# Startup and tail rework of the first block: split and later X loads, the first x split moved to the Scalar engine, modulation matmuls and first-norm transposes placed in other PSUM banks

A Trainium2 kernel in raw Bass, reviewed for correctness before it was run.

## The reference

~~~python
import numpy as np
import jax
import jax.numpy as jnp
def _softmax(x, axis=-1):
    return jax.nn.softmax(x, axis=axis)
def _gelu(x):
    return jax.nn.gelu(x, approximate=True)
def _silu(x):
    return jax.nn.silu(x)
def _sigmoid(x):
    return jax.nn.sigmoid(x)
def _layernorm(x, axis=-1, eps=1e-05):
    m = jnp.mean(x, axis=axis, keepdims=True)
    v = jnp.var(x, axis=axis, keepdims=True)
    return (x - m) / jnp.sqrt(v + eps)
def _scatter_add(tgt, idx, src, axis=0):
    return tgt.at[idx].add(src)
def _segment_sum(src, seg, n):
    return jax.ops.segment_sum(src, seg, n)
kernel_name = 'mk_cond_resid_d2_seqx_r8_5bebac'
def setup_inputs(seed: int=0):
    np.random.seed(seed)
    _w = jnp.asarray
    def _rec_inputs():
        import jax
        import jax.numpy as jnp
        _rk = jax.random.key(seed)
        x = 7.22e-05 + 1 * jax.random.normal(jax.random.fold_in(_rk, 1), (16, 128, 256), jnp.float32)
        _lenS = 128 - jax.random.randint(jax.random.fold_in(_rk, 7), (16,), 0, max(1, 128 // 4) + 1, jnp.int32)
        _lenS2 = 128 - jax.random.randint(jax.random.fold_in(_rk, 8), (16,), 0, max(1, 128 // 4) + 1, jnp.int32)
        cond_2048 = jax.random.bernoulli(jax.random.fold_in(_rk, 11), 0.5063, (16, 256)).astype(jnp.float32)
        return (x, cond_2048)
    x, cond_2048 = _rec_inputs()
    def _L0_cond_setup():
        import jax, jax.numpy as jnp
        import numpy as np
        NH = 8
        NEG = -1e+30
        key = jax.random.key(seed)
        k1, k2, k3, k4 = jax.random.split(key, 4)
        B, D, T = (4, 128, 256)
        x = jax.random.normal(k1, (B, D, T), dtype=jnp.float32)
        mask = jax.random.randint(k2, (B, T), 0, 2).astype(jnp.float32)
        lim = float(np.sqrt(6.0 / (D + D)))
        Wq = jax.random.uniform(k3, (D, D), dtype=jnp.float32, minval=-lim, maxval=lim)
        Wo = jax.random.uniform(k4, (D, D), dtype=jnp.float32, minval=-lim, maxval=lim)
        return {'x': x, 'mask': mask, 'Wq': Wq, 'Wo': Wo}
    _L0_cond_all = _L0_cond_setup()
    _L0_cond_in = {k: v for k, v in _L0_cond_all.items() if k in ('Wq', 'Wo')}
    del _L0_cond_all
    def _L1_cond_setup():
        import jax, jax.numpy as jnp
        import numpy as np
        DIM = 256
        H = 16
        DH = 128
        INNER = H * DH
        MLP = 4 * DIM
        B, T = (2, 256)
        EPS = 1e-06
        def _ln(x):
            mu = jnp.mean(x, axis=-1, keepdims=True)
            var = jnp.var(x, axis=-1, keepdims=True)
            return (x - mu) * jax.lax.rsqrt(var + EPS)
        key = jax.random.key(seed)
        ks = jax.random.split(key, 12)
        s = 0.02
        return {'x': jax.random.normal(ks[0], (B, T, DIM), jnp.float32), 'timestep_embed': jax.random.normal(ks[1], (B, DIM), jnp.float32), 'ada_w': jax.random.normal(ks[2], (DIM, 6 * DIM), jnp.float32) * s, 'ada_b': jnp.zeros((6 * DIM,), jnp.float32), 'qkv_w': jax.random.normal(ks[3], (DIM, 3 * INNER), jnp.float32) * s, 'qkv_b': jnp.zeros((3 * INNER,), jnp.float32), 'out_w': jax.random.normal(ks[4], (INNER, DIM), jnp.float32) * s, 'out_b': jnp.zeros((DIM,), jnp.float32), 'ffn_w1': jax.random.normal(ks[5], (DIM, MLP), jnp.float32) * s, 'ffn_b1': jnp.zeros((MLP,), jnp.float32), 'ffn_w2': jax.random.normal(ks[6], (MLP, DIM), jnp.float32) * s, 'ffn_b2': jnp.zeros((DIM,), jnp.float32)}
    _L1_cond_all = _L1_cond_setup()
    _L1_cond_in = {k: v for k, v in _L1_cond_all.items() if k in ('ada_w', 'ada_b', 'qkv_w', 'qkv_b', 'out_w', 'out_b', 'ffn_w1', 'ffn_b1', 'ffn_w2', 'ffn_b2')}
    del _L1_cond_all
    return {'x': x, 'cond_2048': cond_2048, 'L0_cond_Wq': _L0_cond_in['Wq'], 'L0_cond_Wo': _L0_cond_in['Wo'], 'L1_cond_ada_w': _L1_cond_in['ada_w'], 'L1_cond_ada_b': _L1_cond_in['ada_b'], 'L1_cond_qkv_w': _L1_cond_in['qkv_w'], 'L1_cond_qkv_b': _L1_cond_in['qkv_b'], 'L1_cond_out_w': _L1_cond_in['out_w'], 'L1_cond_out_b': _L1_cond_in['out_b'], 'L1_cond_ffn_w1': _L1_cond_in['ffn_w1'], 'L1_cond_ffn_b1': _L1_cond_in['ffn_b1'], 'L1_cond_ffn_w2': _L1_cond_in['ffn_w2'], 'L1_cond_ffn_b2': _L1_cond_in['ffn_b2']}
def reference(x, cond_2048, L0_cond_Wq, L0_cond_Wo, L1_cond_ada_w, L1_cond_ada_b, L1_cond_qkv_w, L1_cond_qkv_b, L1_cond_out_w, L1_cond_out_b, L1_cond_ffn_w1, L1_cond_ffn_b1, L1_cond_ffn_w2, L1_cond_ffn_b2):
    import jax
    import jax.numpy as jnp
    def _L0_cond_ref(x, mask, Wq, Wo):
        import jax, jax.numpy as jnp
        import numpy as np
        NH = 8
        NEG = -1e+30
        B, D, T = x.shape
        dk = D // NH
        scale = 1.0 / jnp.sqrt(jnp.asarray(dk, x.dtype))
        xt = jnp.transpose(x, (0, 2, 1))
        q = xt @ Wq.T
        qh = q.reshape(B, T, NH, dk).transpose(0, 2, 1, 3)
        scores = scale * jnp.einsum('bhqd,bhkd->bhqk', qh, qh)
        cmask = mask[:, None, None, :]
        rmask = mask[:, None, :, None]
        logits = (scores * cmask + (1.0 - cmask) * NEG) * rmask
        attn = jax.nn.softmax(logits, axis=-1)
        ctx = jnp.einsum('bhqk,bhkd->bhqd', attn, qh)
        ctx = ctx.transpose(0, 2, 1, 3).reshape(B, T, D)
        out = ctx @ Wo.T
        return jnp.transpose(out, (0, 2, 1))
    def _L1_cond_ref(x, timestep_embed, ada_w, ada_b, qkv_w, qkv_b, out_w, out_b, ffn_w1, ffn_b1, ffn_w2, ffn_b2):
        import jax, jax.numpy as jnp
        import numpy as np
        DIM = 256
        H = 16
        DH = 128
        INNER = H * DH
        MLP = 4 * DIM
        B, T = (2, 256)
        EPS = 1e-06
        def _ln(x):
            mu = jnp.mean(x, axis=-1, keepdims=True)
            var = jnp.var(x, axis=-1, keepdims=True)
            return (x - mu) * jax.lax.rsqrt(var + EPS)
        Bc, Tc, D = x.shape
        ada = (timestep_embed @ ada_w + ada_b)[:, None, :]
        shift1, scale1, gate1, shift2, scale2, gate2 = jnp.split(ada, 6, axis=-1)
        x1 = _ln(x) * (1.0 + scale1) + shift1
        qkv = (x1 @ qkv_w + qkv_b).reshape(Bc, Tc, 3, H, DH)
        q, k, v = (qkv[:, :, 0], qkv[:, :, 1], qkv[:, :, 2])
        scale = DH ** (-0.5)
        attn = jnp.einsum('bthd,bshd->bhts', q, k) * scale
        attn = jax.nn.softmax(attn, axis=-1)
        attn_out = jnp.einsum('bhts,bshd->bthd', attn, v).reshape(Bc, Tc, INNER)
        attn_out = attn_out @ out_w + out_b
        x = x + gate1 * attn_out
        x2 = _ln(x) * (1.0 + scale2) + shift2
        h = jax.nn.gelu(x2 @ ffn_w1 + ffn_b1, approximate=False)
        x = x + gate2 * (h @ ffn_w2 + ffn_b2)
        return x
    x = x + _L0_cond_ref(x, cond_2048, L0_cond_Wq, L0_cond_Wo)
    x = x + _L1_cond_ref(x, cond_2048, L1_cond_ada_w, L1_cond_ada_b, L1_cond_qkv_w, L1_cond_qkv_b, L1_cond_out_w, L1_cond_out_b, L1_cond_ffn_w1, L1_cond_ffn_b1, L1_cond_ffn_w2, L1_cond_ffn_b2)
    return x
_drawn_inputs = setup_inputs
def setup_inputs(seed=0):
    import zlib
    import numpy as np
    out = dict(_drawn_inputs(seed))
    spreads = {'L1_cond_ada_b': (0.0, 0.765),
     'L1_cond_qkv_b': (0.0, 0.709),
     'L1_cond_out_b': (0.0, 0.709),
     'L1_cond_ffn_b1': (0.0, 0.8),
     'L1_cond_ffn_b2': (0.0, 0.68)}
    factors = {'L1_cond_qkv_w': 6.023,
     'L1_cond_out_w': 3.813,
     'L1_cond_ffn_w1': 4.302,
     'L1_cond_ffn_w2': 3.969}
    for name, (base, spread) in spreads.items():
        noise = np.random.default_rng([zlib.crc32(name.encode()), seed]).standard_normal(out[name].shape)
        drawn = base * np.exp(spread * noise) if base else spread * noise
        out[name] = jnp.asarray(drawn.astype(out[name].dtype))
    for name, factor in factors.items():
        out[name] = (out[name] * factor).astype(out[name].dtype)
    return out
~~~

## The kernel before

This version passed the check below.

Parts that the change does not touch are left out, as marked.

~~~python
from contextlib import ExitStack
import concourse.bass as bass
from concourse import mybir
ALU = mybir.AluOpType
ACT = mybir.ActivationFunctionType
F32 = mybir.dt.float32
F32R = mybir.dt.float32r
I32 = mybir.dt.int32
AX_X = mybir.AxisListType.X
P = 128
B, T, DIM = 16, 128, 256
NH, DK = 8, 16
UNITS = B // 2 * 4
NEG = -1e30
H, DH = 16, 128
KT = DIM // P
INNER = H * DH
MLP = 4 * DIM
MC = MLP // P
GB = 4
NG = B // GB
GT = GB * T
HP = 32
ROWS_ONE = 48
BIASES = 12 + KT + MC + KT + 3 * H
EPS = 1e-6
QKV_COLS = KT * 3 * INNER
CHUNK = 1024
SC = DH ** -0.5
FFN_BLOCKS = [i * INNER for i in range(4)]
X2_COL = 4 * INNER
LINKS = 12
C_AQ, C_AK, C_BH, C_RA, C_RB, C_CA, C_CB, C_ID = 0, 1, 2, 3, 4, 5, 6, 8
def wait(eng, sem, value):
    if not isinstance(value, int) or value > 0:
        eng.wait_ge(sem, value)
def build(nc, x, cond, Wq, Wo, ada_w, ada_b, qkv_w, qkv_b, out_w, out_b, ffn_w1, ffn_b1, ffn_w2, ffn_b2, consts, out):
    top = ExitStack()
    def sem(name):
        return top.enter_context(nc.semaphore(name))
    def sb(ctx, name, shape, dt=F32):
        return ctx.enter_context(nc.sbuf_tensor(name, shape, dt))
    with top:
        X = sb(top, "X", [P, B, DIM])
# ... lines 45 to 55 left out
        psum = [top.enter_context(nc.psum_tensor(f"bank{i}", [P, 512], F32)) for i in range(2)]
        psum.append(top.enter_context(nc.psum_tensor("pair", [P, 2, 512], F32)))
        ring = top.enter_context(nc.psum_tensor("ring", [P, 4, 512], F32))
# ... lines 59 to 64 left out
        kept = nc.dram_tensor("kept", (B, T, DIM), F32).ap()
# ... lines 66 to 72 left out
class Norm:
    def __init__(self, sem, sb, ctx, tag):
        self.sums = sb(ctx, f"sums_{tag}", [P, GB])
        self.mean = sb(ctx, f"mean_{tag}", [P, GB])
# ... lines 77 to 83 left out
        self.linked = sem(f"linked_{tag}")
def transposed(nc, ident, xn, half, bank):
    for k in range(KT):
        for b in range(2):
# ... lines 88 to 105 left out
def deviations(dve, norm, g):
# ... lines 107 to 113 left out
    for i in range(3):
        dve.tensor_tensor(norm.work[:, :], norm.rst[:, :], norm.rst[:, :], ALU.mult).then_inc(norm.linked, 1)
        wait(dve, norm.linked, g * LINKS + 4 + 3 * i)
        dve.tensor_tensor(norm.work[:, :], norm.work[:, :], norm.half[:, :], ALU.mult).then_inc(norm.linked, 1)
        wait(dve, norm.linked, g * LINKS + 5 + 3 * i)
        dve.scalar_tensor_tensor(norm.rst[:, :], norm.work[:, :], 1.5, norm.rst[:, :], ALU.add,
# ... lines 120 to 126 left out
def first_block(nc, sem, sb, x, cond, Wq, Wo, ada_w, ada_b, qkv_w, qkv_b, out_b, ffn_b1, ffn_b2,
                consts, X, w_hi, w_lo, cst, ada, gb1, gb2, bias, qkvb, qb_s, adab, ob, b2, ident, psum, ring,
                norm1, dve_n1, pe_n1):
    NGR = UNITS // 4
    LAST = 4 * (NGR - 1) + 8
    SPLIT0 = 2
    LQ, LG = 10 * 16, 3 * 16
    vbank, tbank = psum[0], psum[1]
    O = psum[2]
    with ExitStack() as ctx:
# ... lines 137 to 148 left out
        QS = sb(ctx, "QS", [P, 2, 4, 512], F32R)
        KS = sb(ctx, "KS", [P, 2, 4, 512], F32R)
        mx = sb(ctx, "mx", [P, 4, 2], F32R)
        pt = sb(ctx, "pt", [P, 2, 2, 2, 512])
        V = sb(ctx, "V", [P, 2, 4, NH, HP])
# ... lines 154 to 158 left out
        ctxT = late[:, 1536:2048]
        x0h, x0l, ws_h, ws_l, one_h, zero, h0, mbr = (
            w_hi[:, 6144 + 512 * i:6144 + 512 * (i + 1)] for i in range(8))
        x0m = pt[:, 1, 1, 1, :]
        wqo = pt[:, 1, 0, 0, 0:2 * P].rearrange("p (i n) -> p i n", i=2)
        cnd = pt[0:B, 1, 0, 1, 0:DIM]
        cols = sb(ctx, "cols", [P, 3])
        flat = stage[:, :, :].rearrange("p a n -> p (a n)")
        bias_rows = flat[0:BIASES, 6 * DIM:6 * DIM + P]
        aw = [[flat[:, 0:6 * DIM]], [V[:, 0, :, :, :].rearrange("p k h d -> p (k h d)"), xm[:, :]]]
        l_cst, l_small, l_wq, l_w, l_x0, l_x1, l_x2, l_x, l_ada = (sem(n) for n in (
            "l_cst", "l_small", "l_wq", "l_w", "l_x0", "l_x1", "l_x2", "l_x", "l_ada"))
        dve_zero, pe_wq, act_ws, dve_ws, dve_x0, act_mbr, pe_st, act_h, dve_st = (sem(n) for n in (
            "dve_zero", "pe_wq", "act_ws", "dve_ws", "dve_x0", "act_mbr", "pe_st", "act_h", "dve_st"))
        l_mb = [sem("l_mb0"), sem("l_mb1")]
        l_q = [sem("l_q0"), sem("l_q1")]
        l_qd = [sem("l_qd0"), sem("l_qd1")]
        l_nb, pool_nb = sem("l_nb"), sem("pool_nb")
        qd = nc.dram_tensor("qd", (2, NH, 3, DK, 512), F32).ap()
        rowd = nc.dram_tensor("rowd", (2, B, DIM), F32).ap()
        l_st = [sem("l_st0"), sem("l_st1")]
        act_set, dve_set, set_done, pool_set, pe_wT, pe_ada, ada_done = (sem(n) for n in (
            "act_set", "dve_set", "set_done", "pool_set", "pe_wT", "pe_ada", "ada_done"))
        pool_m, pool_x, pe_q, act_q1, dve_ql, pe_v, act_v = (sem(n) for n in (
# ... lines 183 to 187 left out
        CHUNKS = QKV_COLS // CHUNK
        def normal(b):
            return mb[:, b // 2, b % 2 * DIM:(b % 2 + 1) * DIM]
        def adaw(k, m):
            i, c = divmod(m, 8 if k else 12)
            return aw[k][i][:, c * P:(c + 1) * P]
# ... lines 194 to 198 left out
        with nc.Block() as block:
            @block.sync
            def _(sp):
                def mask(g):
                    wait(sp, pool_x, g - 2)
                    if g == 2:
                        sp.wait_ge(dve_x0, 1)
                        sp.wait_ge(act_mbr, 1)
                    src = cond[2 * g:2 * g + 2, :].rearrange("b d -> (b d)").partition_broadcast(P)
# ... lines 208 to 217 left out
                def spread(g):
# ... lines 219 to 227 left out
                    for s in range(2):
                        for dst, r, c, n in ((KS, 0, 1, 2), (KS, 2, 0, 1), (QS, 0, 0, 3)):
                            r = 64 * s + r * DK
                            sp.dma_start(dst[r:r + n * DK, g % 2, :, :].bitcast(F32),
                                         v[s, DK * c:DK * (c + n)]).then_inc(l_q[g % 2], 16)
                def weights(c):
                    if c >= 2:
                        sp.wait_ge(pool_lo, 2 * (c - 1))
                    k, n = divmod(c, 3 * INNER // CHUNK)
                    sp.dma_start(stage[:, c % 2, :], qkv_v[:, k, n * CHUNK:(n + 1) * CHUNK]).then_inc(l_st[c % 2], 16)
                sp.dma_start(X[:, 0:2, :], x[0:2].rearrange("b p d -> p b d")).then_inc(l_x0, 16)
                mask(0)
                sp.dma_start(X[:, 2:4, :], x[2:4].rearrange("b p d -> p b d")).then_inc(l_x1, 16)
                mask(1)
                sp.wait_ge(pool_nb, 1)
                sp.dma_start(rowd.rearrange("t b d -> b t d"), rows[:, :, :]).then_inc(l_nb, 16)
                sp.dma_start(X[:, 4:8, :], x[4:8].rearrange("b p d -> p b d")).then_inc(l_x2, 16)
                mask(2)
                gather(1)
                weights(0)
                sp.wait_ge(l_nb, 16)
                spread(1)
                sp.dma_start(X[:, 8:B, :], x[8:B].rearrange("b p d -> p b d")).then_inc(l_x, 16)
                weights(1)
                for g in range(NGR):
                    if g and g + 1 < NGR:
                        spread(g + 1)
                    if g + 3 < NGR:
                        mask(g + 3)
                    if g and 2 * g + 1 < CHUNKS:
                        weights(2 * g + 1)
                    if g + 2 < NGR:
                        gather(g + 2)
                    if 2 * g + 2 < CHUNKS:
                        weights(2 * g + 2)
                sp.wait_ge(pool_lo, 2 * CHUNKS)
                sp.dma_start(aw[0][0], ada_w[0:P, :]).then_inc(l_ada, 16)
                row = 0
                for src in (ada_b, out_b, ffn_b1, ffn_b2, qkv_b):
                    n = src.shape[0] // P
                    sp.dma_start(bias_rows[row:row + n, :], src.rearrange("(n p) -> n p", p=P)).then_inc(l_small, 16)
                    row += n
                sp.wait_ge(pool_x, NGR - 1)
                sp.dma_start(aw[1][1], ada_w[P:2 * P, 8 * P:12 * P]).then_inc(l_ada, 16)
                sp.wait_ge(pe_pv, 4 * (NGR - 1))
                sp.dma_start(aw[1][0], ada_w[P:2 * P, 0:8 * P]).then_inc(l_ada, 16)
            @block.gpsimd
            def _(pool):
                def masked(g):
                    wait(pool, pool_x, g - 1)
                    wait(pool, l_mb[g % 2], 16 * (g // 2 + 1))
                    pool.wait_ge((l_x1, l_x2, l_x)[min(g // 2, 2)], 16)
                    pool.tensor_tensor(xm[:, :].rearrange("p (b d) -> p b d", b=2), X[:, 2 * g:2 * g + 2, :],
                                       mb[:, g % 2, :].rearrange("p (b d) -> p b d", b=2),
                                       ALU.mult).then_inc(pool_m, 1)
                    wait(pool, pool_m, 2 * g - 1)
                    wait(pool, pe_q, g - 1)
                    pool.tensor_copy(xh[:, :], xm[:, :]).then_inc(pool_m, 1)
                    wait(pool, pool_m, 2 * g)
                    pool.tensor_tensor(xl[:, :], xm[:, :], xh[:, :].bitcast(F32), ALU.subtract).then_inc(pool_x, 1)
                pool.memset(V[:, :, :, :, DK + 1:HP], 0.0)
                pool.memset(V[:, :, :, :, DK:DK + 1], 1.0).then_inc(pool_set, 1)
                pool.wait_ge(l_w, 32)
                pool.tensor_copy(rows[:, 0, :], cnd)
                pool.tensor_scalar(rows[:, 1, :], cnd, -NEG * DK ** 0.5, NEG * DK ** 0.5, ALU.mult, ALU.add).then_inc(pool_nb, 1)
                masked(1)
                for n in range(UNITS):
# ... lines 295 to 297 left out
                    if 0 <= m < 2 * CHUNKS:
                        wait(pool, act_hi, m + 1)
                        pool.tensor_tensor(w_lo[:, m * 512:(m + 1) * 512],
                                           stage[:, m // 2 % 2, m % 2 * 512:m % 2 * 512 + 512],
# ... lines 302 to 304 left out
            def _(pe):
                def project(g):
                    wait(pe, pool_x, g)
                    wait(pe, act_v, g - 1)
                    products(nc, vbank[:, :], lambda k: wq_h[:, :], lambda k: wq_l[:, :], lambda k: xh[:, :],
                             lambda k: xl[:, :], True, True, range(1)).then_inc(pe_q, 1)
                def values(g):
                    taken = min(g + 1, NGR - 1)
                    wait(pe, act_q1, taken)
                    wait(pe, dve_ql, taken)
                    for bk in range(4):
                        last = nc.tensor.matmul(vbank[:, bk * P:(bk + 1) * P],
                                                X[:, 2 * g + bk // 2, bk % 2 * P:(bk % 2 + 1) * P], wT[:, 0, :],
                                                start=True, stop=True)
                    last.then_inc(pe_v, 1)
                def modulations(part):
                    for m in range(3 * part, 3 * part + 3):
                        for k in range(KT):
                            last = nc.tensor.matmul(ring[:, 1, m * B:(m + 1) * B], adaw(k, m),
                                                    cndT[:, k, :], start=(k == 0), stop=(k == KT - 1))
                    last.then_inc(pe_ada, 1)
                def zeros(count):
                    for i in range(count):
                        nc.tensor.matmul(ring[:, 0, :], zero[:, 0:P], zero, start=True, stop=True)
                def stack(j):
                    bank = O[:, min(j, 1), :]
                    w = slice(j * P, (j + 1) * P)
                    if j == 0:
                        pe.wait_ge(dve_zero, 4)
                        pe.wait_ge(act_mbr, 1)
                    nc.tensor.matmul(bank, one_h[:, 0:P], mbr, start=True, stop=False)
                    if j == 0:
                        pe.wait_ge(act_ws, 1)
                        pe.wait_ge(dve_x0, 2)
                    nc.tensor.matmul(bank, ws_h[:, w], x0h, start=False, stop=False)
                    if j == 0:
                        pe.wait_ge(dve_ws, 1)
                    nc.tensor.matmul(bank, ws_l[:, w], x0h, start=False, stop=False)
                    if j == 0:
                        pe.wait_ge(dve_x0, 3)
                    nc.tensor.matmul(bank, ws_h[:, w], x0l, start=False, stop=True).then_inc(pe_st, 1)
                def scores(n, b):
                    g, j = divmod(n, 4)
                    if g == 0 and b == 0:
                        pe.wait_ge(dve_st, j + 1)
                    elif j == 0 and b == 0:
                        pe.wait_ge(l_q[g % 2], LQ * nth(g))
                    if n == 0 and b == 1:
                        pe.wait_ge(dve_set, 2)
                    wait(pe, act_exp, 4 * (n - 1) + 2 * b + 2)
                    for kt in range(2):
                        for s in range(2):
# ... lines 357 to 384 left out
                pe.wait_ge(dve_zero, 1)
                zeros(6)
                pe.wait_ge(l_cst, 16)
                pe.wait_ge(l_wq, 16)
                nc.tensor.transpose(tbank[:, 0:P], wqo[:, 0, :], ident).then_inc(pe_wq, 1)
                zeros(4)
                pe.wait_ge(l_w, 32)
                nc.tensor.transpose(ring[:, 3, 0:P], wqo[:, 1, :], ident)
                for k in range(KT):
                    last = nc.tensor.transpose(ring[:, 3, 256 + k * B:256 + (k + 1) * B], cnd[:, k * P:(k + 1) * P],
                                               ident[0:B, 0:B])
                last.then_inc(pe_wT, 1)
                zeros(3)
                stack(0)
                for n in range(LAST + 1):
                    if n < UNITS:
                        scores(n, 0)
                    if 0 <= n - 1 < UNITS:
                        shift(n - 1, 1)
                    if n == 0:
                        pe.wait_ge(act_set, 1)
                        pe.wait_ge(dve_set, 1)
# ... lines 407 to 429 left out
                    if g is not None:
                        wait(pe, act_ctxT, g + 1)
                        nc.tensor.matmul(tbank[:, :], wT[:, 1, :], ctxT, start=True, stop=True).then_inc(pe_out, 1)
                    if n % 4 == 2 and n // 4 + 2 < NGR:
                        project(n // 4 + 2)
                    if n % 4 == 3 and n // 4 + 1 < NGR:
                        values(n // 4 + 1)
                    if n < UNITS:
                        shift(n, 0)
                        scores(n, 1)
                    if 0 <= n - 1 < UNITS:
                        if (n - 1) % 4 == 0:
                            wait(pe, act_v, (n - 1) // 4 + 1)
                        if (n - 1) % 2 == 0:
                            wait(pe, act_o, (n - 1) // 2 - 1)
                        wait(pe, act_exp, 4 * n)
                        pv(n - 1, 0)
                        pv(n - 1, 1)
                    if n == 0:
                        values(0)
                    if n == UNITS:
                        pe.wait_ge(act_exp, 4 * UNITS)
                        pe.wait_ge(l_small, 80)
                        nc.tensor.transpose(ring[:, 1, 12 * B:12 * B + BIASES], bias_rows, ident[0:BIASES, 0:BIASES])
                        pe.wait_ge(l_ada, 48)
                        for part in range(4):
                            modulations(part)
                    if n == UNITS + 1:
                        pe.wait_ge(dve_n1, 1)
                        pe.wait_ge(act_exp, 4 * UNITS)
                        for half in range(2):
                            transposed(nc, ident, normal, half, (vbank, ring[:, 0, :])[half]).then_inc(pe_n1, 1)
            @block.scalar
            def _(act):
                act.dma_start(wqo[:, 0, :], Wq).then_inc(l_wq, 16)
                act.dma_start(cst[:, :], consts).then_inc(l_cst, 16)
                act.dma_start(cnd, cond).then_inc(l_w, 16)
                act.dma_start(wqo[:, 1, :], Wo).then_inc(l_w, 16)
                def heads(w):
                    return w.rearrange("p (h r) -> p h r", r=64)[:, :, 0:3 * DK].rearrange("p h (c d) -> p h c d", c=3)
                def stack(j):
# ... lines 471 to 475 left out
                act.wait_ge(dve_zero, 2)
                nc.scalar.copy(heads(ws_h), tbank[:, 0:P].rearrange("p (h d) -> p h d", d=DK)[:, :, None, :]
                               .to_broadcast([P, NH, 3, DK])).then_inc(act_ws, 1)
                act.wait_ge(act_ws, 1)
                nc.scalar.copy(wq_h[:, :].rearrange("p (h d) -> p h d", d=DK),
                               heads(ws_h).bitcast(F32)[:, :, 0, :]).then_inc(act_set, 1)
                act.wait_ge(l_mb[0], 16)
                nc.scalar.copy(mbr, mb[:, 0, :]).then_inc(act_mbr, 1)
                nc.scalar.copy(identr[:, :], ident)
                def queries(g):
                    wait(act, pe_q, g)
                    if g > 1:
                        act.wait_ge(l_qd[(g - 1) % 2], LG * nth(g - 1))
                    nc.scalar.copy(qh[:, :], vbank[:, :]).then_inc(act_q1, 1)
                def values(g):
                    wait(act, pe_v, g + 1)
                    if g == 0:
                        act.wait_ge(pool_set, 1)
                    nc.scalar.copy(V[:, g % 2, :, :, 0:DK],
                                   vbank[:, :].rearrange("p (k h d) -> p k h d", k=4, h=NH)).then_inc(act_v, 1)
                def exponentials(n, b):
                    if b == 0:
# ... lines 498 to 500 left out
                    for s in range(2):
                        wait(act, pe_sh, 4 * n + 2 * b + s + 1)
                        nc.scalar.activation(pt[:, n % 2, b, s, :], ring[:, 2 * b + s, :], ACT.Exp,
                                             scale=DK ** -0.5).then_inc(act_exp, 1)
                def sums(g, half):
                    wait(act, pe_pv, 4 * g + 2 * half + 2)
                    if g:
                        wait(act, pe_oT, 2 * g + half - 1)
                    nc.scalar.copy(oT[:, half, :], O[:, half, :]).then_inc(act_o, 1)
                act.wait_ge(dve_zero, 5)
                stack(0)
                for n in range(LAST + 1):
# ... lines 513 to 527 left out
                    if g is not None:
                        wait(act, pe_ctxT, g + 1)
                        nc.scalar.copy(ctxT, tbank[:, :]).then_inc(act_ctxT, 1)
                    if n % 4 == 3 and n // 4 + 1 < NGR:
                        values(n // 4 + 1)
# ... lines 533 to 541 left out
                    if n == UNITS - 4:
                        act.wait_ge(pool_x, NGR - 1)
                        act.wait_ge(l_q[(NGR - 1) % 2], LQ * nth(NGR - 1))
                        act.wait_ge(dve_x, 2)
                        row_sums(nc, norm1, X, 0, normal)
# ... lines 547 to 549 left out
            def _(dve):
                count = [0]
                def chain(ins):
                    count[0] += 1
                    ins.then_inc(set_done, 1)
                    dve.wait_ge(set_done, count[0])
                def low(g):
                    wait(dve, act_q1, g)
                    dve.tensor_tensor(ql[:, :], vbank[:, :], qh[:, :].bitcast(F32), ALU.subtract).then_inc(dve_ql, 1)
                def maxima(n, b):
                    for s in range(2):
                        wait(dve, pe_s, 4 * n + 2 * b + s + 1)
                        dve.tensor_reduce(mx[:, 2 * b + s, :], ring[:, 2 * b + s, :].rearrange("p (k q) -> p k q", k=2),
                                          AX_X, ALU.max, negate=True).then_inc(dve_max, 1)
                def modulated():
                    dve.wait_ge(pe_ada, 4)
                    chain(dve.tensor_copy(bias[:, :], ring[:, 1, 12 * B:12 * B + BIASES]))
                    chain(dve.tensor_tensor(ada[:, :, :], ring[:, 1, 0:12 * B].rearrange("p (m b) -> p m b", m=12),
                                            adab[:, :, None].to_broadcast([P, 12, B]), ALU.add))
                    chain(dve.tensor_scalar(ada[:, 2:4, :], ada[:, 2:4, :], 1.0, None, ALU.add))
                    chain(dve.tensor_scalar(ada[:, 8:10, :], ada[:, 8:10, :], 1.0, None, ALU.add))
                    chain(dve.tensor_tensor(gb1[:, :, :], ada[:, 4:6, :], ob[:, :, None].to_broadcast([P, KT, B]),
                                            ALU.mult))
                    chain(dve.tensor_tensor(gb2[:, :, :], ada[:, 10:12, :], b2[:, :, None].to_broadcast([P, KT, B]),
                                            ALU.mult))
                    dve.tensor_scalar(qb_s[:, :], qkvb[:, 0, :], SC, None, ALU.mult).then_inc(ada_done, 1)
                def stack(j):
# ... lines 577 to 581 left out
                TINY = 2.0 ** -12
# ... lines 583 to 587 left out
                dve.memset(ones, TINY / P).then_inc(dve_zero, 1)
                dve.wait_ge(l_cst, 16)
                dve.tensor_scalar(cols[:, 0:1], cst[:, C_BH:C_BH + 1], -NEG * DK ** 0.5 / TINY / TINY, 1.0,
                                  ALU.mult, ALU.add)
# ... lines 592 to 596 left out
                    return w.rearrange("p (h r) -> p h r", r=64)[:, :, 0:3 * DK].rearrange("p h (c d) -> p h c d", c=3)
                dve.tensor_tensor(heads(ws_l), tbank[:, 0:P].rearrange("p (h d) -> p h d", d=DK)[:, :, None, :]
                                  .to_broadcast([P, NH, 3, DK]), heads(ws_h).bitcast(F32),
                                  ALU.subtract).then_inc(dve_ws, 1)
                dve.wait_ge(l_x0, 16)
                dve.wait_ge(l_mb[0], 16)
                dve.tensor_tensor(x0m.rearrange("p (b d) -> p b d", b=2), X[:, 0:2, :],
                                  mb[:, 0, :].rearrange("p (b d) -> p b d", b=2), ALU.mult).then_inc(dve_x0, 1)
                dve.wait_ge(dve_x0, 1)
                dve.tensor_copy(x0h, x0m).then_inc(dve_x0, 1)
                dve.wait_ge(dve_x0, 2)
                dve.tensor_tensor(x0l, x0m, x0h.bitcast(F32), ALU.subtract).then_inc(dve_x0, 1)
                dve.wait_ge(act_set, 1)
                dve.tensor_tensor(wq_l[:, :], tbank[:, 0:P], wq_h[:, :].bitcast(F32), ALU.subtract)
                dve.tensor_copy(wT[:, 0, :], tbank[:, 0:P]).then_inc(dve_set, 1)
                stack(0)
                dve.wait_ge(pe_wT, 1)
                dve.tensor_copy(cndT[:, :, :], ring[:, 3, 256:256 + KT * B].rearrange("p (k n) -> p k n", k=KT))
                dve.tensor_copy(wT[:, 1, :], ring[:, 3, 0:P]).then_inc(dve_set, 1)
                for n in range(LAST + 1):
                    if n < UNITS:
                        maxima(n, 0)
                    if n == 0:
# ... lines 620 to 650 left out
                    if n == UNITS:
                        deviations(dve, norm1, 0)
                        normal_rows(dve, norm1, normal, X, 0).then_inc(dve_n1, 1)
                    if n == UNITS + 1:
                        modulated()
# ... lines 656 to 669 left out
def layers(nc, sem, sb, kept, saved, norm1, dve_n1, pe_n1, norm2, X, w_hi, w_lo, wo_hi, wo_lo, ada, gb1, gb2, b1,
           qkvb, qb_s, ident, banks, out_w, ffn_w1, ffn_w2, x2f, act_x2, dve_x2, pe_f1, out):
    UN = NG * H
    Qb, Kb, Vb, Sb, Tb, Ob = banks[0:6]
    Yb = banks[6:8]
    with ExitStack() as ctx:
# ... lines 676 to 678 left out
        Q = sb(ctx, "Q", [P, 2, GT])
        K = sb(ctx, "K", [P, 2, GT])
        V = sb(ctx, "Vv", [P, 2, GB, 2 * DH])
# ... lines 682 to 702 left out
        turned = nc.dram_tensor("turned", (2, P * GT), F32).ap()
# ... lines 704 to 708 left out
        UF = NG * MC
# ... lines 710 to 717 left out
        LN_SUMS, LN_SQUARES, LN_DEV, LN_ROWS, LN_TURN = 5, 6, 7, 10, 12
# ... lines 719 to 742 left out
        with nc.Block() as block:
# ... lines 744 to 807 left out
            def _(pe):
                pe.wait_ge(act_m1, 1)
                pe.wait_ge(dve_m1, 1)
                def project(bank, part, hd):
                    def w(t):
                        return lambda k: t[:, k * 3 * INNER + part * INNER + hd * DH:
# ... lines 814 to 816 left out
                def fstep(t):
# ... lines 818 to 828 left out
                    if 0 <= t < UF:
# ... lines 830 to 840 left out
                        for d in range(KT):
                            c0 = FFN_BLOCKS[KT + c // 4] + c % 4 * DIM + d * P
                            products(nc, Yf[g % 2][d][:, :], lambda k: w_hi[:, c0:c0 + P],
                                     lambda k: w_lo[:, c0:c0 + P], lambda k: hid[0][:, c % 4, :],
                                     lambda k: hid[1][:, c % 4, :], c == 0, c == MC - 1, range(1)).then_inc(pe_f2, 1)
                    if c == 1 and g >= 1:
                        pe.wait_ge(dve_xo if g > 1 else dve_xa, 2 * (g - 1) if g > 1 else 2 * NG)
# ... lines 848 to 867 left out
                def step(g, h):
# ... lines 869 to 885 left out
                    if nxt is not None:
                        if hn == 0:
                            wait(pe, dve_x1, g + 2)
                        project(Qb, 0, hn).then_inc(pe_q, 1)
                    if old is not None:
                        if isinstance(old, int) and old == UN - 1:
# ... lines 892 to 918 left out
                    if h in N1 and group(g) and group(g + 1):
# ... lines 920 to 922 left out
                        if h == N1[1]:
                            wait(pe, act_m1, g + 2)
                        transposed(nc, ident, xn, h - N1[0], Tb).then_inc(pe_n1, 1)
                    if h in N2 and group(g) and group(g - 1):
                        wait(pe, dve_n2, g)
# ... lines 928 to 931 left out
                        if h == N2[1]:
                            wait(pe, act_m2, g)
                        transposed(nc, ident, xn, h - N2[0], Tb).then_inc(pe_n2, 1)
                    if nxt is not None:
                        project(Kb, 1, hn).then_inc(pe_k, 1)
# ... lines 937 to 961 left out
            def _(act):
                def modulate(dst, b0, scale, shift, done, bank=Tb):
                    for k in range(KT):
                        for b in range(2):
                            last = nc.scalar.activation(dst(k, b), bank[:, (2 * k + b) * P:(2 * k + b + 1) * P],
                                                        ACT.Identity, bias=ada[:, shift + k, bass.ds(b0 + b, 1)],
                                                        scale=ada[:, scale + k, bass.ds(b0 + b, 1)])
                    last.then_inc(done, 1)
                act.wait_ge(pe_n1, 1)
                modulate(lambda k, b: x1f[:, k, b * T:(b + 1) * T], 0, 2, 0, act_m1, Qb)
                def step(g, h):
                    n, old, nxt = unit(g, h, 0), unit(g, h, -2), unit(g, h, 1)
                    hn, ho = (h + 1) % H, (h - 2) % H
                    if h == H - 1 and group(g + 1):
                        wait(act, pe_vv, H * (g + 1))
                        wait(act, act_m1, g + 2)
                        wait(act, dve_m1, g + 2)
                        nc.scalar.copy(x1h[:, :, :], x1f[:, :, :]).then_inc(act_x1, 1)
                    if h == 2 and group(g - 1):
                        wait(act, pe_y, H * g)
# ... lines 982 to 986 left out
                    if isinstance(g, int) and g == NG - 1 and h == H - 1:
                        act.wait_ge(pe_vv, UN)
                        act.wait_ge(dve_m2, NG - 1)
                        nc.scalar.copy(split_input(w_hi, w_lo)[0][:, :, 0:GT], x2f[:, :, 0:GT]).then_inc(act_x2, 1)
                    if n is not None:
                        wait(act, dve_mx, n + 1)
# ... lines 993 to 1003 left out
                    if old is not None:
                        wait(act, pe_o, old + 1)
                        nc.scalar.activation(oh[:, :], Ob[:, :], ACT.Identity,
                                             bias=qkvb[:, 2, ho:ho + 1]).then_inc(act_oh, 1)
                    if h == N1[0] and group(g) and group(g + 1):
                        wait(act, pe_n1, 2 * g + 3)
                        wait(act, dve_x1, g + 1)
                        if isinstance(g, int) and g == 0:
# ... lines 1012 to 1017 left out
                    if nxt is not None:
# ... lines 1019 to 1022 left out
                        nc.scalar.activation(K[:, hn % 2, :], Kb[:, :], ACT.Identity,
                                             bias=qkvb[:, 1, hn:hn + 1]).then_inc(act_k, 1)
                    if group(g) and group(g + 1):
                        if h == N1[0] - 4:
# ... lines 1027 to 1031 left out
                    if group(g) and group(g - 1):
                        if h == N2[0] - 4:
                            wait(act, dve_xa, 2 * g)
                            if group(g + 1):
                                wait(act, pe_n1, 2 * g + 4)
                            row_sums(nc, norm2, X, g - 1, xn)
                        if h == N2[0] - 3:
                            row_squares(nc, act, norm2, X, g - 1, xn)
                    if isinstance(g, int) and (g == -1 or (g == 0 and h < 7)):
                        i = h + 1 if g == 0 else 0
                        act.wait_ge(l_wo, 16 * (i + 1))
                        nc.scalar.copy(wo_hi[:, i * 512:(i + 1) * 512], raw[:, :]).then_inc(act_wo, 1)
                    if isinstance(g, int) and g == NG - 1 and h >= H - 8:
                        i = h - (H - 8)
# ... lines 1046 to 1048 left out
                        c0 = FFN_BLOCKS[i // 2] + i % 2 * 512
                        nc.scalar.copy(w_hi[:, c0:c0 + 512], raw[:, :]).then_inc(act_fhi, 1)
                def fstep(t):
                    g, c = divmod(t, MC)
                    if t == -2:
                        nc.scalar.activation(norm2.taken[:, :], norm2.mean[:, 0:1], ACT.Gelu)
                    if c == 0 and g >= 1:
                        act.wait_ge(pe_f2, 2 * MC * g - 1)
                        wait(act, pe_y2t, 2 * (g - 1))
                        for b in range(GB):
                            bb = (g - 1) * GB + b
                            nc.scalar.activation(yf[:, 0, b * T:(b + 1) * T], Yf[(g - 1) % 2][0][:, b * T:(b + 1) * T],
                                                 ACT.Identity, bias=gb2[:, 0, bb:bb + 1],
                                                 scale=ada[:, 10, bb:bb + 1]).then_inc(act_y2, 1)
                    nxt = t + 2
                    if nxt < UF:
# ... lines 1065 to 1067 left out
                        nc.scalar.activation(hf[:, nxt % 2, :], Hb[nxt % 2][:, :], ACT.Gelu,
                                             bias=b1[:, cn:cn + 1]).then_inc(act_g, 1)
                        act.wait_ge(act_g, nxt + 1)
                        nc.scalar.copy(hid[0][:, cn % 4, :], hf[:, nxt % 2, :]).then_inc(act_hh, 1)
                    if t == LN_SUMS:
                        act.wait_ge(pool_flo, 8)
# ... lines 1074 to 1093 left out
            def _(dve):
                def modulate(dst, b0, scale, shift, done):
                    for k in range(KT):
                        for b in range(2):
# ... lines 1098 to 1100 left out
                    last.then_inc(done, 1)
                dve.wait_ge(pe_n1, 2)
                modulate(lambda k, b: x1f[:, k, (2 + b) * T:(3 + b) * T], 2, 2, 0, dve_m1)
                def step(g, h):
# ... lines 1105 to 1143 left out
                    if h == N1[1] and group(g) and group(g + 1):
                        wait(dve, pe_n1, 2 * g + 4)
                        if isinstance(g, int) and g == 0:
                            dve.wait_ge(pool_wo, 8)
# ... lines 1148 to 1227 left out
            @block.gpsimd
            def _(pool):
                def step(g, h):
                    n = unit(g, h, 0)
                    if n is not None:
                        wait(pool, dve_ri, n + 1)
                        if isinstance(n, int) and n == UN - 1:
                            w = plain(probs).rearrange("p (b k) -> p b k", b=GB)
# ... lines 1236 to 1240 left out
                    if isinstance(g, int) and (g == -1 or (g == 0 and h < 7)):
                        i = h + 1 if g == 0 else 0
                        pool.wait_ge(act_wo, i + 1)
                        pool.tensor_tensor(wo_lo[:, i * 512:(i + 1) * 512], raw[:, :],
                                           wo_hi[:, i * 512:(i + 1) * 512].bitcast(F32),
                                           ALU.subtract).then_inc(pool_wo, 1)
                    if isinstance(g, int) and g == NG - 1 and h >= H - 8:
                        i = h - (H - 8)
                        c0 = FFN_BLOCKS[i // 2] + i % 2 * 512
                        pool.wait_ge(act_fhi, i + 1)
                        pool.tensor_tensor(w_lo[:, c0:c0 + 512], raw[:, :], w_hi[:, c0:c0 + 512].bitcast(F32),
                                           ALU.subtract).then_inc(pool_flo, 1)
                run(pool, step, lambda t: None)
_INS = ["x", "cond_2048", "L0_cond_Wq", "L0_cond_Wo", "L1_cond_ada_w", "L1_cond_ada_b", "L1_cond_qkv_w",
# ... lines 1255 to 1268 left out
def kernel(**inputs):
# ... lines 1270 to 1275 left out
    for name in _INS:
        a = _np.ascontiguousarray(inputs[name])
        arrays[f"in_{name}_dram"] = a
        args.append(nc.dram_tensor(f"in_{name}_dram", a.shape, _mybir.dt.from_np(a.dtype), kind="ExternalInput").ap())
    arrays["stack_constants"] = constants(_np)
    args.append(nc.dram_tensor("stack_constants", (P, C_ID + P), F32, kind="ExternalInput").ap())
    out = nc.dram_tensor("out_dram", (B, T, DIM), F32, kind="ExternalOutput").ap()
# ... lines 1283 to 1286 left out
~~~

## The change

The change shortens the two ends of the first block. At the start, the late half of X is loaded in two pieces behind the more urgent mask, gather and weight transfers, the high part of the first masked x is rounded on the Scalar engine instead of the Vector engine, and three filler matmuls are dropped. At the end, the adaLN modulation matmuls go into `vbank`, which is idle by then, so half of them run one unit earlier without waiting for the last exponentials. The first-norm transposes then use `ring[:, 1, :]`, and the next stage reads that bank as `Ob`.

~~~diff
--- before.py
+++ after.py
@@ -165,10 +165,11 @@
         cols = sb(ctx, "cols", [P, 3])
         flat = stage[:, :, :].rearrange("p a n -> p (a n)")
         bias_rows = flat[0:BIASES, 6 * DIM:6 * DIM + P]
         aw = [[flat[:, 0:6 * DIM]], [V[:, 0, :, :, :].rearrange("p k h d -> p (k h d)"), xm[:, :]]]
-        l_cst, l_small, l_wq, l_w, l_x0, l_x1, l_x2, l_x, l_ada = (sem(n) for n in (
-            "l_cst", "l_small", "l_wq", "l_w", "l_x0", "l_x1", "l_x2", "l_x", "l_ada"))
+        l_cst, l_small, l_wq, l_w, l_x0, l_x1, l_x2, l_ada, act_x0 = (sem(n) for n in (
+            "l_cst", "l_small", "l_wq", "l_w", "l_x0", "l_x1", "l_x2", "l_ada", "act_x0"))
+        l_x = [sem("l_x3"), sem("l_x4")]
         dve_zero, pe_wq, act_ws, dve_ws, dve_x0, act_mbr, pe_st, act_h, dve_st = (sem(n) for n in (
             "dve_zero", "pe_wq", "act_ws", "dve_ws", "dve_x0", "act_mbr", "pe_st", "act_h", "dve_st"))
         l_mb = [sem("l_mb0"), sem("l_mb1")]
         l_q = [sem("l_q0"), sem("l_q1")]
@@ -246,10 +247,8 @@
                 gather(1)
                 weights(0)
                 sp.wait_ge(l_nb, 16)
                 spread(1)
-                sp.dma_start(X[:, 8:B, :], x[8:B].rearrange("b p d -> p b d")).then_inc(l_x, 16)
-                weights(1)
                 for g in range(NGR):
                     if g and g + 1 < NGR:
                         spread(g + 1)
                     if g + 3 < NGR:
@@ -257,10 +256,15 @@
                     if g and 2 * g + 1 < CHUNKS:
                         weights(2 * g + 1)
                     if g + 2 < NGR:
                         gather(g + 2)
+                    if g == 0:
+                        weights(1)
                     if 2 * g + 2 < CHUNKS:
                         weights(2 * g + 2)
+                    if g < 2:
+                        i = 8 + 4 * g
+                        sp.dma_start(X[:, i:i + 4, :], x[i:i + 4].rearrange("b p d -> p b d")).then_inc(l_x[g], 16)
                 sp.wait_ge(pool_lo, 2 * CHUNKS)
                 sp.dma_start(aw[0][0], ada_w[0:P, :]).then_inc(l_ada, 16)
                 row = 0
                 for src in (ada_b, out_b, ffn_b1, ffn_b2, qkv_b):
@@ -275,9 +279,9 @@
             def _(pool):
                 def masked(g):
                     wait(pool, pool_x, g - 1)
                     wait(pool, l_mb[g % 2], 16 * (g // 2 + 1))
-                    pool.wait_ge((l_x1, l_x2, l_x)[min(g // 2, 2)], 16)
+                    pool.wait_ge((l_x1, l_x2, l_x[0], l_x[1])[g // 2], 16)
                     pool.tensor_tensor(xm[:, :].rearrange("p (b d) -> p b d", b=2), X[:, 2 * g:2 * g + 2, :],
                                        mb[:, g % 2, :].rearrange("p (b d) -> p b d", b=2),
                                        ALU.mult).then_inc(pool_m, 1)
                     wait(pool, pool_m, 2 * g - 1)
@@ -319,9 +323,9 @@
                     last.then_inc(pe_v, 1)
                 def modulations(part):
                     for m in range(3 * part, 3 * part + 3):
                         for k in range(KT):
-                            last = nc.tensor.matmul(ring[:, 1, m * B:(m + 1) * B], adaw(k, m),
+                            last = nc.tensor.matmul(vbank[:, m * B:(m + 1) * B], adaw(k, m),
                                                     cndT[:, k, :], start=(k == 0), stop=(k == KT - 1))
                     last.then_inc(pe_ada, 1)
                 def zeros(count):
                     for i in range(count):
@@ -334,15 +338,15 @@
                         pe.wait_ge(act_mbr, 1)
                     nc.tensor.matmul(bank, one_h[:, 0:P], mbr, start=True, stop=False)
                     if j == 0:
                         pe.wait_ge(act_ws, 1)
-                        pe.wait_ge(dve_x0, 2)
+                        pe.wait_ge(act_x0, 1)
                     nc.tensor.matmul(bank, ws_h[:, w], x0h, start=False, stop=False)
                     if j == 0:
                         pe.wait_ge(dve_ws, 1)
                     nc.tensor.matmul(bank, ws_l[:, w], x0h, start=False, stop=False)
                     if j == 0:
-                        pe.wait_ge(dve_x0, 3)
+                        pe.wait_ge(dve_x0, 2)
                     nc.tensor.matmul(bank, ws_h[:, w], x0l, start=False, stop=True).then_inc(pe_st, 1)
                 def scores(n, b):
                     g, j = divmod(n, 4)
                     if g == 0 and b == 0:
@@ -393,9 +397,8 @@
                 for k in range(KT):
                     last = nc.tensor.transpose(ring[:, 3, 256 + k * B:256 + (k + 1) * B], cnd[:, k * P:(k + 1) * P],
                                                ident[0:B, 0:B])
                 last.then_inc(pe_wT, 1)
-                zeros(3)
                 stack(0)
                 for n in range(LAST + 1):
                     if n < UNITS:
                         scores(n, 0)
@@ -446,20 +449,21 @@
                         pv(n - 1, 0)
                         pv(n - 1, 1)
                     if n == 0:
                         values(0)
-                    if n == UNITS:
-                        pe.wait_ge(act_exp, 4 * UNITS)
+                    if n == UNITS - 1:
+                        pe.wait_ge(act_v, NGR)
                         pe.wait_ge(l_small, 80)
-                        nc.tensor.transpose(ring[:, 1, 12 * B:12 * B + BIASES], bias_rows, ident[0:BIASES, 0:BIASES])
+                        nc.tensor.transpose(vbank[:, 12 * B:12 * B + BIASES], bias_rows, ident[0:BIASES, 0:BIASES])
                         pe.wait_ge(l_ada, 48)
-                        for part in range(4):
-                            modulations(part)
+                    if UNITS - 1 <= n <= UNITS:
+                        for part in range(2):
+                            modulations(2 * (n - UNITS + 1) + part)
                     if n == UNITS + 1:
                         pe.wait_ge(dve_n1, 1)
                         pe.wait_ge(act_exp, 4 * UNITS)
                         for half in range(2):
-                            transposed(nc, ident, normal, half, (vbank, ring[:, 0, :])[half]).then_inc(pe_n1, 1)
+                            transposed(nc, ident, normal, half, (ring[:, 1, :], ring[:, 0, :])[half]).then_inc(pe_n1, 1)
             @block.scalar
             def _(act):
                 act.dma_start(wqo[:, 0, :], Wq).then_inc(l_wq, 16)
                 act.dma_start(cst[:, :], consts).then_inc(l_cst, 16)
@@ -481,8 +485,10 @@
                                heads(ws_h).bitcast(F32)[:, :, 0, :]).then_inc(act_set, 1)
                 act.wait_ge(l_mb[0], 16)
                 nc.scalar.copy(mbr, mb[:, 0, :]).then_inc(act_mbr, 1)
                 nc.scalar.copy(identr[:, :], ident)
+                act.wait_ge(dve_x0, 1)
+                nc.scalar.copy(x0h, x0m).then_inc(act_x0, 1)
                 def queries(g):
                     wait(act, pe_q, g)
                     if g > 1:
                         act.wait_ge(l_qd[(g - 1) % 2], LG * nth(g - 1))
@@ -562,10 +568,10 @@
                         dve.tensor_reduce(mx[:, 2 * b + s, :], ring[:, 2 * b + s, :].rearrange("p (k q) -> p k q", k=2),
                                           AX_X, ALU.max, negate=True).then_inc(dve_max, 1)
                 def modulated():
                     dve.wait_ge(pe_ada, 4)
-                    chain(dve.tensor_copy(bias[:, :], ring[:, 1, 12 * B:12 * B + BIASES]))
-                    chain(dve.tensor_tensor(ada[:, :, :], ring[:, 1, 0:12 * B].rearrange("p (m b) -> p m b", m=12),
+                    chain(dve.tensor_copy(bias[:, :], vbank[:, 12 * B:12 * B + BIASES]))
+                    chain(dve.tensor_tensor(ada[:, :, :], vbank[:, 0:12 * B].rearrange("p (m b) -> p m b", m=12),
                                             adab[:, :, None].to_broadcast([P, 12, B]), ALU.add))
                     chain(dve.tensor_scalar(ada[:, 2:4, :], ada[:, 2:4, :], 1.0, None, ALU.add))
                     chain(dve.tensor_scalar(ada[:, 8:10, :], ada[:, 8:10, :], 1.0, None, ALU.add))
                     chain(dve.tensor_tensor(gb1[:, :, :], ada[:, 4:6, :], ob[:, :, None].to_broadcast([P, KT, B]),
@@ -602,10 +608,9 @@
                 dve.wait_ge(l_mb[0], 16)
                 dve.tensor_tensor(x0m.rearrange("p (b d) -> p b d", b=2), X[:, 0:2, :],
                                   mb[:, 0, :].rearrange("p (b d) -> p b d", b=2), ALU.mult).then_inc(dve_x0, 1)
                 dve.wait_ge(dve_x0, 1)
-                dve.tensor_copy(x0h, x0m).then_inc(dve_x0, 1)
-                dve.wait_ge(dve_x0, 2)
+                dve.wait_ge(act_x0, 1)
                 dve.tensor_tensor(x0l, x0m, x0h.bitcast(F32), ALU.subtract).then_inc(dve_x0, 1)
                 dve.wait_ge(act_set, 1)
                 dve.tensor_tensor(wq_l[:, :], tbank[:, 0:P], wq_h[:, :].bitcast(F32), ALU.subtract)
                 dve.tensor_copy(wT[:, 0, :], tbank[:, 0:P]).then_inc(dve_set, 1)
@@ -967,9 +972,9 @@
                                                         ACT.Identity, bias=ada[:, shift + k, bass.ds(b0 + b, 1)],
                                                         scale=ada[:, scale + k, bass.ds(b0 + b, 1)])
                     last.then_inc(done, 1)
                 act.wait_ge(pe_n1, 1)
-                modulate(lambda k, b: x1f[:, k, b * T:(b + 1) * T], 0, 2, 0, act_m1, Qb)
+                modulate(lambda k, b: x1f[:, k, b * T:(b + 1) * T], 0, 2, 0, act_m1, Ob)
                 def step(g, h):
                     n, old, nxt = unit(g, h, 0), unit(g, h, -2), unit(g, h, 1)
                     hn, ho = (h + 1) % H, (h - 2) % H
                     if h == H - 1 and group(g + 1):
~~~

## The check

The check is the build for the chip, then a run in the instruction-level simulator with its race detector on. The run must end, and the outputs must be finite and agree with the reference within bounds. The ways it can end:

A. it passes
B. a data race: two accesses to the same memory (SBUF, PSUM or DRAM) that nothing orders, a PSUM bank conflict among them
C. a semaphore race: a wait that different increments can meet, or an increment or clear that is not ordered with a wait and can change what the wait sees
D. deadlock or hang: instructions wait on each other for ever, whether the build finds the cycle, the simulator stops, or the run times out
E. NaN or inf turns up in an output or on the way
F. wrong values: finite, but they differ from the reference by more than the check allows
G. a read of memory that was never written or still holds another tile's data, or an access out of bounds
H. the build refuses the kernel: no space, an operand or instruction that the hardware rules do not allow, or a check of the builder such as low-precision accumulation
I. the chip stops the program with an error

## The review, before the run

**PSUM bank `vbank`.** The bias transpose and modulations now write it at n = 31 and 32.
- Its last earlier writer is `values(7)` at n = 27; the last `project` is at n = 22.
- Its readers are ACT `queries`/`values` and DVE `low`. `values(7)` waits `act_q1` and `dve_ql` at `taken` = 7, and `pe.wait_ge(act_v, NGR)` needs 8, which ACT reaches with `values(7)`.
- Columns: 12·16 + 72 = 264, within 512.
- Each pair has `start=(k == 0)` directly followed by its accumulating matmul, so clearing the bank's written-bits harms no open group.
- Parts are 0,1 at n = 31 and 2,3 at n = 32, so `pe_ada` reaches 4. DVE reads after `dve.wait_ge(pe_ada, 4)`.
- The old version left transposed data in `vbank` from n = 33 to the end, so the tail steps do not write it.
- The next block's PE waits `dve_m1`, which follows `modulated()` on DVE, before it writes Qb.

**`ring[:, 1, :]`.** It is written at n = 33 after `act_exp` ≥ 128, so every exponential, and every maximum before it, is finished. `modulated` no longer reads it. If `ring[:, 0]` is Tb (index 4), then `ring[:, 1]` is index 5, Ob. The list is not shown, but the old pairing of `vbank` with Qb and `ring[:, 0]` with the DVE half fits. PE first writes Ob after `act_m1`.

**Earlier wait for the ada weights.** PE at n = 31 waits `l_ada` 48 and `l_small` 80.
- SP needs `pool_lo` 24, `pool_x` 7 and `pe_pv` 28; unit 27's pv is issued at n = 28.
- `pool_lo` 24 depends on ACT's last high split. In the old order `spread(6)`, needed at n = 24, already stood behind `pool_lo` ≥ 18. That puts split m at about step m + 6 or earlier, so m = 23 falls by about step 30. No cycle.
- The DMAs into `stage`, `xm` and `V[:, 0]` keep their guards; group 7 uses `V[:, 1]`.

**x0 split.**
- ACT waits `dve_x0` 1, then writes `x0h` with `act_x0`. DVE waits `act_x0` before subtracting. PE waits `act_x0` 1 and `dve_x0` 2.
- `dve_x0` now totals 2, and no visible wait asks for 3. `mask(2)` needs only 1.
- ACT does `act_ws`, `act_set` and `act_mbr` before the new wait, and DVE's `x0m` needs none of ACT's later work, so there is no cycle.
- `x0m` lies in `pt[:, 1, 1, 1, :]`, overwritten by unit 1's exponential. That waits on PE's shift, which follows `stack(0)` and its `dve_x0` 2.
- `x0h` in `w_hi` is overwritten at m = 12, long after `stack(3)`.
- ACT already produces fp32r with the same copy for `mbr`.

**X loads.** `(l_x1, l_x2, l_x[0], l_x[1])[g // 2]` covers batches 2–3, 4–7, 8–11 and 12–15 for g = 1, 2–3, 4–5 and 6–7. Each semaphore counts one DMA to 16. `values(g)` gets its order through `act_q1` ≥ min(g+1, 7) → `pe_q` → `pool_x`. X[8:12] is issued before `mask(4)` and X[12:16] before `mask(6)`, so `masked` gains no later dependency.

**Least trusted: `weights(1)` behind `gather(2)`.** Chunk 1 feeds m = 2, 3. `gather(2)` needs `project(2)` (PE n = 2), `queries(2)` and `low(2)`. A deadlock would need ACT to attempt m = 2 before `queries(2)`, or Pool to attempt it before `masked(2)`. The guard `0 <= m` implies m lags n by at least one, so m = 2 comes at step 3 or later. PE's `values(1)` at n = 3 already needs `act_q1` 2, and DVE does not wait on the weight split. `weights(1)` is issued exactly once.

**Other checks.** Dropping `zeros(3)` removes only filler writes to `ring[:, 0]`. The semaphore names unpack nine to nine. An omitted line that still uses `l_x` as one semaphore, or waits `dve_x0` 3, would break this; nothing visible calls for one.

A 0.80, B 0.06, C 0.02, D 0.06, E 0.01, F 0.02, G 0.01, H 0.02, I 0.00.
Forecast: A.

## The result

The version passed the check. It also gave the right result on a Trainium2 chip.

## Which parts matter

Each of these was run through the same check:

- the change without its part at lines 323 to 344 (from `last = nc.tensor.matmul(ring[:, 1, m * B:(m + 1) * B], adaw(k, m),`) of the kernel before: deadlocked ("DeadlockException: Deadlock detected! / simulate(): machine quiescent with 33 timeline(s) still parked — deadlock: /   core 0 I-1704: parked on SemWait { wait: SyncWait { sync_type: semaphore, id: 122, ant_name: Some("pe_st"), wait_mode: sem_ge_imm, wait_value: Some(1), wait_reg: None }, receive_overhead_ns: 8 }")

## Why

**The `dve_x0` count (decided by a run).** The change takes one `.then_inc(dve_x0, 1)` off the Vector engine, because the copy into `x0h` moves to the Scalar engine with its own `act_x0`. `dve_x0` now ends at 2: one from the product into `x0m`, one from the subtraction into `x0l`. `stack(0)` on the Tensor engine was renumbered to match: `pe.wait_ge(act_x0, 1)` before the first use of `x0h`, `pe.wait_ge(dve_x0, 2)` before `x0l`.

The run with the lines at 323 to 344 put back shows the slip. In code order, the Tensor engine passes the old `dve_x0` 2, then stands at `pe.wait_ge(dve_x0, 3)` before the fourth matmul of `stack(0)`, the one that carries `.then_inc(pe_st, 1)`. The Vector engine's two increments both stand before its own `stack(0)`, and no third follows in the lines shown. `pe_st` therefore stays at 0, and the tool reports a timeline parked on `pe_st` at 1. That waiter is very likely the Scalar or Vector `stack(0)`; those bodies are left out and the message names no engine. The same part also held the modulations' move to `vbank`, but the run stopped before that could show.

**The `x0h` handover.** The Scalar engine waits `dve_x0` 1 before it reads `x0m`; the Vector engine waits `act_x0` 1 before it subtracts. Neither waits on later work of the other. `x0l` is computed from the stored `x0h`, so high and low still add up whichever engine rounded.

**Modulations in `vbank`.** The last earlier write is `values(7)` at n = 27. The Tensor engine waits `act_v` at `NGR` = 8 before the bias transpose, and `values(7)` itself waited for `act_q1` and `dve_ql` at 7. The columns end at 12·16 + 72 = 264 of 512. Two parts at n = 31 and two at n = 32 give `pe_ada` = 4, which `modulated` waits for.

**First-norm transposes.** `modulated` now reads `vbank` at the Vector engine's n = 33. In the lines shown, the Tensor engine's transposes at n = 33 wait for `dve_n1` and `act_exp` and for nothing from `modulated`, and `dve_n1` is raised at n = 32. Had half 0 stayed in `vbank`, nothing shown would order that write after the read (not run). Moving it to `ring[:, 1, :]` holds because the modulations have left that bank and `act_exp` at 128 ends its other uses in the lines shown. The next stage must then read `Ob`; with `Qb` kept, it would take the modulation data if `Qb` is `vbank`, as the old pairing implies (not run). The bank list is left out, and the correct output supports the pairing.

**X in two loads.** Each half has its own semaphore, counted once to 16. The index `[g // 2]` sends g = 6 and 7 to `l_x[1]`; the old `min(g // 2, 2)` would have left batches 12–15 without a wait on their own semaphore (not run). X[12:16] goes out at the end of SP's g = 1, before `mask(6)` at g = 3, so `masked(6)` meets no new obstacle.

**Waits that now come earlier.** The Tensor engine waits `l_ada` 48 at n = 31. SP needs `pe_pv` 28 for it, and unit 27 is issued at n = 28. SP also needs `pool_lo` 24. `spread(7)`, needed at n = 28, stands behind `weights(11)` and its `pool_lo` 20, so at most four of the 24 splits can remain by then. `weights(1)` now stands behind `mask(3)` and `gather(2)`. The passing run closes both; the exact loop steps are left out.

**Not settled.** Only one part was run without. That each other edit is needed rests on reading. No time was shown, so the gain is open.

## On a chip

The version also gave the right result on a Trainium2 chip, so a wrong value on the chip is closed for that run. The check counts a PSUM bank conflict as a race, and it passed. Such a conflict matters on a chip: the Trainium skill's page "PSUM — Partial Sum Buffer" says two engines in one bank and quadrant at once raise an error and can corrupt data, and here the waits quoted above are part of what keeps `vbank` and `ring` clear of that. No speed on the chip is shown.

## The review in hindsight

The forecast was right. Two steps decided it. One was the count, "`dve_x0` now totals 2, and no visible wait asks for 3", checked against the renumbered waits in `stack`. The other was following `vbank` from its last writer, `values(7)`, to its new readers, and checking that the transposes had left that bank.

The closing remark that an omitted line which "waits `dve_x0` 3, would break this" names the very failure that the run with a part left out produced.

The place named as least trusted, `weights(1)` behind `gather(2)`, held, and nothing shown makes it the most fragile one. The bound on the last split was taken from `spread(6)` and `pool_lo` 18. `spread(7)` behind `weights(11)` with `pool_lo` 20 is a later but looser check on the same order: it allows four of the 24 splits after n = 28, so by itself it does not put the last one before n = 31. One gap remains: the review did not say that half 0 of the transposes had to leave `vbank` because `modulated` reads it at the same step, though it checked both ends of that move.

## What to carry to other kernels

When an increment moves from one engine's semaphore to another's, recount the old semaphore's total and search every wait on it: here one wait left at 3 with a total of 2 stopped the whole machine, and the one parked wait printed in the message named a different semaphore, `pe_st`. When work moves into another PSUM bank, list that bank's last writer and readers, what else writes it at the same step, and which name the next stage reads it by. When one DMA becomes two and a reader waits for one of them alone, give each its own semaphore; the Trainium skill's page "DMA: Bandwidth & Descriptors" says that with two in flight on one semaphore, a count can be met by the wrong transfer.
